# A change to a kernel

A Trainium2 kernel in raw Bass. Each change is traced through the code before it is run; then its result is given, and at the end why.

## The inputs

From the reference program:

~~~python
kernel_name = 'mk_gnn_resnorm_d2_gnn_r8_3e3e88'
~~~

The reference program's inputs, by name, type and shape:

~~~text
x: float32 [6250, 256]
src: int32 [200000]
dst: int32 [200000]
edge_attr_64: float32 [200000, 64]
edge_weight: float32 [200000]
L0_gnn_W_edge: float32 [64, 64]
L0_gnn_W_n2m: float32 [128, 256]
L0_gnn_Wq: float32 [128, 128]
L0_gnn_bq: float32 [128]
L0_gnn_Wk: float32 [128, 128]
L0_gnn_bk: float32 [128]
L0_gnn_Wv: float32 [128, 128]
L0_gnn_bv: float32 [128]
L0_gnn_We: float32 [128, 64]
L0_gnn_Wskip: float32 [128, 128]
L0_gnn_bskip: float32 [128]
L0_gnn_Wbeta: float32 [1, 384]
L0_gnn_W_m2n: float32 [256, 128]
L1_gnn_wq: float32 [256, 256]
L1_gnn_bq: float32 [256]
L1_gnn_wk: float32 [256, 256]
L1_gnn_bk: float32 [256]
L1_gnn_wv: float32 [256, 256]
L1_gnn_bv: float32 [256]
L1_gnn_ws: float32 [256, 256]
L1_gnn_bs: float32 [256]
L1_gnn_we: float32 [1, 1]
L1_gnn_be: float32 [1]
L1_gnn_g1: float32 [256]
L1_gnn_b1: float32 [256]
L1_gnn_g2: float32 [256]
L1_gnn_b2: float32 [256]
L1_gnn_w_ff1: float32 [256, 512]
L1_gnn_b_ff1: float32 [512]
L1_gnn_w_ff2: float32 [512, 256]
L1_gnn_b_ff2: float32 [256]
~~~

## The kernel

This version passes the check below. Parts that the changes do not touch are left out, as marked.

~~~python
from contextlib import ExitStack
import numpy as np
import concourse.bass as bass
from concourse import mybir
F32, BF16, I32 = mybir.dt.float32, mybir.dt.bfloat16, mybir.dt.int32
ALU = mybir.AluOpType
ACT = mybir.ActivationFunctionType
ENGINE = mybir.EngineType
AX = mybir.AxisListType
P = 128
N, E, D = 6250, 200000, 256
DM, DR, HEADS = 128, 64, 4
OUTC = DM // HEADS
NW = -(-N // P)
NP = NW * P
JT = 4
SUPER = JT * P
NS = -(-E // SUPER)
# ... lines 19 to 21 left out
NC = -(-(NS + NW - 1) // CH)
NPAIR = NC * CH
SG = -(-NS // P)
# ... lines 25 to 27 left out
OHS = 4
LEAD = 5
SUMMED = (((), (), (0,), (1, 2), (3,), (4, 5), (6,), (7,)),
          ((), (), (0,), (1,), (2, 3), (4,), (5, 6), (7,)))
ONE_HOTS = ((), (), (2, 3), (4,), (5, 6), (7,), (), ())
SLOTS = 2 * CH
# ... lines 34 to 39 stand in the diff
        eng.wait_ge(sem, value)
def stand_by(eng, gate, sem, value):
    if isinstance(value, int):
        after(eng, sem, value)
    else:
        eng.wait_ge(sem, value)
        eng.sem_inc(gate, 1)
def build(nc, a, out):
    ctx = ExitStack()
    with ctx:
        def sb(name, shape, dt=F32):
            return ctx.enter_context(nc.sbuf_tensor(name, shape, dt))
        def sem(name):
            return ctx.enter_context(nc.semaphore(name))
# ... lines 54 to 56 left out
        q0_d = dram("q0_d", (NW, P, DM))
        xr_d = dram("xr_d", (NW, P, DM))
# ... lines 59 to 63 left out
        ident = sb("ident", [P, P])
        iota_row = sb("iota_row", [P, P])
        iota_col = sb("iota_col", [P, 1])
        ones = sb("ones", [P, P])
        tri = sb("tri", [P, P])
# ... lines 69 to 73 left out
        w_n2m = sb("w_n2m", [P, 2, DM])
        w_qkvs = sb("w_qkvs", [P, 4 * DM])
        b_qkvs = sb("b_qkvs", [P, 4 * DM])
        w_edge = sb("w_edge", [DR, DR])
        w_et = sb("w_et", [DR, DM])
        w_c = sb("w_c", [P, DM])
        w_beta = sb("w_beta", [P, 3, DM])
        w_gate = sb("w_gate", [P, 2, DM])
# ... lines 82 to 93 left out
        sched = sb("sched", [P, SG, 3], I32)
        sched_w = sb("sched_w", [P, SG, 3], I32)
        sched_f = sb("sched_f", [P, SG, 3])
        n_win = sb("n_win", [P, SG])
        d_win = sb("d_win", [P, SG])
        start = sb("start", [P, SG])
        base_tab = sb("base_tab", [P, NPAIR])
        node_tab = sb("node_tab", [P, NPAIR])
        keep_tab = sb("keep_tab", [P, NPAIR])
        pair_tab = sb("pair_tab", [1, NPAIR, 4], I32)
        land_tab = sb("land_tab", [1, NPAIR, 2], I32)
        slot_tab = sb("slot_tab", [1, NPAIR], I32)
        start_tab = sb("start_tab", [1, SG * P], I32)
        src_all = sb("src_all", [P, NS * JT], I32)
        last_pair = sb("last_pair", [P, 4])
        last_int = sb("last_int", [1, P], I32)
        ps = ctx.enter_context(nc.psum_tensor("ps", [P, 8, 512], F32))
# ... lines 111 to 113 left out
        pair_no, t_of, w_of = [dst_row[b][:, 0:NPAIR].bitcast(F32) for b in range(3)]
        row_i, slot_i, even_i = (dst_row[3][0:1, 0:NPAIR], ea[0][0:1, 0:NPAIR].bitcast(I32),
                                 ea[1][0:1, 0:NPAIR].bitcast(I32))
        fresh, rest = ea[2][:, 0:NPAIR], ea[3][:, 0:NPAIR]
# ... lines 118 to 126 left out
        begun = oh_space[:, 0:SG * NPAIR].rearrange("p (g n) -> p g n", g=SG)
# ... lines 128 to 141 left out
        full = sb("full", [P, P])
# ... lines 143 to 159 left out
        msg_space = sb("msg", [P, OHS * JT * (DM + HEADS)])
        msg = [msg_space[:, b * JT * (DM + HEADS):(b + 1) * JT * (DM + HEADS)].rearrange("p (j n) -> p j n", j=JT)
               for b in range(OHS)]
        stepped = msg_space[:, 0:SG * NPAIR].rearrange("p (g n) -> p g n", g=SG)
# ... lines 164 to 166 left out
        def slot_buffers(*shape):
            bufs = []
            for b in range(U):
# ... lines 170 to 172 left out
                bufs.append(buf.rearrange("p (k n) -> p k n", n=shape[1]) if len(shape) == 2 else buf)
            return bufs
        def norm_buffers():
            return [slot_buffers(n) for n in (6, 2, 1, 1)]
        nrow, nacc, nsum, nres = slot_buffers(D), slot_buffers(D + 1), slot_buffers(D + 1), slot_buffers(D + 1)
        nT, nT2, nden = slot_buffers(4, P), slot_buffers(4, P), slot_buffers(HEADS)
        shared = list(used)
# ... lines 180 to 190 stand in the diff
        s_cst = sem("constants_and_windows_ready")
        s_start = sem("starts_ready")
        s_begun = sem("begun_and_last_ready")
        s_pairs = sem("pairs_and_last_ready")
        s_tab = sem("tables_ready")
        s_wcp, s_wc = sem("edge_weight_product"), sem("edge_weight_ready")
        s_phase = sem("phase_done")
        phases = [0]
        def end_phase(eng, n):
            eng.drain().then_inc(s_phase, 1)
            eng.wait_ge(s_phase, 5 * n)
# ... lines 202 to 209 left out
        def window(ap, w):
            return ap[bass.ds(w, 1)].rearrange("o p c -> (o p) c")
        def node_rows(ap, w):
            return ap[bass.ds(w * P, P), :]
        def slots(name):
            return [sem(f"{name}{b}") for b in range(U)]
        n0 = dict(load=slots("n0_loaded"), store=slots("n0_stored"), m=sem("n0_m"), mT=sem("n0_mT"),
                  big=sem("n0_projected"), kv=sem("n0_biased"))
        loaded = slots("n_loaded")
        n1 = dict(load=loaded, store=slots("n1_stored"), z=sem("n1_gate_sum"), en=sem("n1_gate_exp"),
                  mix=sem("n1_mixed"), tp=sem("n1_mixedT"), tc=sem("n1_mixedT_copied"), y=sem("n1_out"),
                  x1=sem("n1_x1"), xt=sem("n1_x1T"), xc=sem("n1_x1T_copied"),
                  q=sem("n1_qT"), qc=sem("n1_qT_copied"), qk=sem("n1_qk"), high=sem("n1_high"), low=sem("n1_low"), split=sem("n1_split"))
        def turns(b):
            return -(-(NW - b) // U)
        def loaded2(b, k):
            return 48 * (turns(b) + k)
        n2 = dict(load=loaded, store=slots("n2_stored"), mean=sem("n2_attention"), tp=sem("n2_T"),
# ... lines 228 to 231 left out
        roots2 = [(sem(f"n2_var{r}"), sem(f"n2_rstd{r}")) + tuple(bufs) for r, bufs in enumerate((norm_att, norm_ffn, norm_end))]
        def edge_sems(n):
# ... lines 234 to 236 left out
            s = {x: sem(f"l{n}_{x}") for x in names if n == 0 or x not in ("e", "added")}
            for x in ("gathered", "stored"):
                s[x] = [sem(f"l{n}_{x}{b}") for b in range(2)]
            return s
        s_l = [edge_sems(0), edge_sems(1)]
        for x in ("ld_row", "ld_q", "ld_ea"):
            s_l[0][x] = s_l[1][x] = [sem(f"{x}{b}") for b in range(PLACES)]
        s_kept = sem("sources_loaded_indices_kept")
        s_idx = [sem(f"ld_idx{st}") for st in range(CH)]
# ... lines 246 to 248 left out
        L0, L1 = Layer(), Layer()
        L0.s, L0.H, L0.D, L0.table, L0.q_d, L0.acc_d, L0.AW = s_l[0], HEADS, DM, kv_d, q0_d, acc0_d, DM + HEADS
        L1.s, L1.H, L1.D, L1.table, L1.q_d, L1.acc_d, L1.AW = s_l[1], 1, D, x1_d, q1_d, acc1_d, D + 1
        L0.oht, L0.qw = [b[:, 0:SUPER] for b in place], [b[:, SUPER:SUPER + DM] for b in place]
        L1.oht = [b[:, 0:HB].bitcast(BF16) for b in place]
        L1.qw = [b[:, HB:HB + 3 * (D + 1) // 2 + 1].bitcast(BF16)[:, 0:3 * (D + 1)] for b in place]
        L0.rows, L1.rows = kv_rows, x1_rows
        L0.summed, L1.summed = SUMMED
        L0.idx_before, L1.idx_before = 0, 16 * NC
        L0.loads_before, L1.loads_before = 0, 16 * NPAIR // PLACES
        L0.idx_sem, L1.idx_sem = s_idx, [s_idx[0]] * CH
        for L in (L0, L1):
            L.R = NI * L.H
        def chunks(eng, emit):
            emit(0, 0, True, False)
            for c in range(1, NC):
                emit(c, c % 2, True, True)
            emit(NC, NC % 2, False, True)
        def loads_done(L, c, st):
# ... lines 268 to 286 stand in the diff
                return ps[:, 2 * b, :]
            return ps[:, 2 * b:2 * b + 2, :].rearrange("p k n -> p (k n)")
        def e_ps(b):
            return ps[:, 2 * b + 1, :]
        def agg_ps(L, b):
            return ps[:, 4 + b, 0:L.AW]
        turn_ps = ps[:, 6, :]
        arr_ps, back_ps, so_ps = ps[:, 7, 0:P], ps[:, 7, P:P + 2 * NI], ps[:, 6, 3 * P:3 * P + HEADS]
# ... lines 295 to 329 stand in the diff
                def free_idx(c):
                    wait(s["masked"], c - 1)
                def load_idx(c, par, steps):
                    for st in steps:
                        wait(s_idx[st], 16 * c)
                        t = sp.value_load(pair_tab[0:1, CH * c + st, 0:1])
                        sp.dma_start(idx[par][:, st, :], a["idx"][bass.ds(t, 1)].rearrange("o p c -> (o p) c"))\
                          .then_inc(s_idx[st], 16)
                def keep_idx(c, par):
                    for st in range(CH):
                        wait(s_idx[st], 16 * (c + 1))
                    sp.dma_start(window(idx_d, c), idx[par][:, :, :].rearrange("p s j -> p (s j)")).then_inc(s_kept, 16)
                def load_idx_chunk(c, par):
                    wait(s_idx[0], L.idx_before + 16 * c)
                    sp.dma_start(idx[par][:, :, :].rearrange("p s j -> p (s j)"), window(idx_d, c)).then_inc(s_idx[0], 16)
# ... lines 345 to 370 left out
                def emit(c, par, scores, sums):
# ... lines 372 to 381 left out
                    for st in range(CH):
# ... lines 383 to 385 left out
                        if st == (1 if L is L0 else 2) and not last:
                            free_idx(c + 1)
                            if L is L0:
                                wait(s_kept, 16 * (c + 1))
# ... lines 390 to 396 left out
                for b in range(2):
                    sp.wait_ge(s["stored"][b], 16 * NPAIR // 2)
                sp.wait_ge(s_kept, 16 * (NC + 1))
            edge_loads(L0)
            end_phase(sp, 2)
            def n1_load(w, b, k):
                wait(n1["x1"], w - U + 1)
                sp.dma_start(nacc[b][:, 0:L0.AW], window(acc0_d, sp.value_load(last_int[0:1, bass.ds(w, 1)]))).then_inc(n1["load"][b], 16)
                sp.dma_start(nxr[b][:, :], window(xr_d, w)).then_inc(n1["load"][b], 16)
                sp.dma_start(nrow[b][:, :], node_rows(a["x"], w)).then_inc(n1["load"][b], 16)
            def n1_store_x1(w, b, k):
                wait(n1["x1"], w + 1)
                sp.dma_start(node_rows(x1_d, w), nres[b][:, 0:D]).then_inc(n1["store"][b], 16)
            def n1_store_q(w, b, k):
                wait(n1["split"], w + 1)
                sp.dma_start(window(q1_d, w).rearrange("p (k n) -> p k n", k=3), nq[b][:, :, :])\
# ... lines 413 to 419 stand in the diff
            def n2_load(w, b, k):
                wait(n2["tp"], w - U + 1)
                wait(n2["skip"], w - U + 1)
                wait(n2["load"][b], loaded2(b, k))
                sp.dma_start(nacc[b][:, :], window(acc1_d, sp.value_load(last_int[0:1, bass.ds(w, 1)]))).then_inc(n2["load"][b], 16)
                sp.dma_start(nrow[b][:, :], node_rows(x1_d, w)).then_inc(n2["load"][b], 16)
            def n2_load_again(w, b, k):
                wait(roots2[2][0], w - U + 1)
                wait(n2["load"][b], loaded2(b, k) + 32)
                sp.dma_start(nagain[b][:, :], node_rows(x1_d, w)).then_inc(n2["load"][b], 16)
            def n2_store(w, b, k):
                wait(n2["res"], w + 1)
                sp.dma_start(node_rows(out, w), nres[b][:, 0:D]).then_inc(n2["store"][b], 16)
            pipeline(sp, (n2_load, -2), (n2_load_again, 1), (n2_store, 6))
            for b in range(U):
                sp.wait_ge(n2["store"][b], 16 * turns(b))
        @block.gpsimd
        def _(pool):
# ... lines 438 to 440 left out
            pool.drain().then_inc(s_iota, 1)
# ... lines 442 to 470 left out
            for h in (HEADS, 1):
                pool.affine_select(out=sel_j[h][:, :], in_=sel_j[h][:, :], compare_op=ALU.is_ge, fill=0.0, base=h - 1,
                                   pattern=[[h, NI]], channel_multiplier=-1)
# ... lines 474 to 480 stand in the diff
                s = L.s
                summed = s["msg" if L is L0 else "agg"]
                starts = {}
                for t in range(NS):
# ... lines 485 to 491 stand in the diff
                    after(pool, s["gathered"][t % 2], 64 * (t // 2))
                    for j in range(JT):
                        pool.indirect_dma_start(
                            out=L.rows[:, t % SLOTS, j, 0:D], out_offset=None, in_=L.table,
                            in_offset=bass.IndirectOffsetOnAxis(ap=src_all[:, t * JT + j:t * JT + j + 1], axis=0))\
# ... lines 497 to 505 left out
            def n1_split(w, b, k):
# ... lines 507 to 509 left out
                pool.tensor_tensor(nq[b][:, 2, :], nlow[b][:, :], nq[b][:, 1, :], ALU.subtract).then_inc(n1["split"], 1)
# ... lines 511 to 516 left out
            def n2_skip(w, b, k):
                pool.wait_ge(n2["load"][b], loaded2(b, k) + 32)
                after(pool, roots2[0][0], w - U + 1)
                pool.tensor_tensor(nskip[b][:, :], nrow[b][:, :], rows1[:, BS, :], ALU.add).then_inc(n2["skip"], 1)
            def n2_x2_bias(w, b, k):
                pool.wait_ge(n2["x2"], w + 1)
                after(pool, roots2[1][0], w - U + 1)
                pool.tensor_tensor(nup[b][:, :], nx2[b][:, :], rows1[:, BF2, :], ALU.add).then_inc(n2["up"], 1)
            def n2_x1_bias(w, b, k):
                pool.wait_ge(n2["load"][b], loaded2(b, k + 1))
                pool.tensor_tensor(nagain[b][:, :], nagain[b][:, :], rows1[:, B2, :], ALU.add).then_inc(n2["end"], 1)
            pipeline(pool, (n2_skip, -1), (n2_x1_bias, 4), (n2_x2_bias, 2), (root(roots2[1]), 4), (root(roots2[0]), 1),
# ... lines 529 to 549 stand in the diff
                def spread_nodes(c, st):
                    c, st = c + st // CH, st % CH
                    g = CH * c + st
# ... lines 553 to 571 left out
                def messages(c, par, st):
                    wait(s["agg"], CH * c + st - OHS + 1)
                    act.activation(msg[st % OHS][:, :, :].rearrange("p j (h c) -> p j h c", h=HEADS)[:, :, :, OUTC],
                                   prob[par][:, st * JT:(st + 1) * JT, :], ACT.Copy).then_inc(s["msgp"], 1)
                def store(c, st):
# ... lines 577 to 579 left out
                    act.dma_start(window(L.acc_d, g), acc[st % ACCS][:, 0:L.AW]).then_inc(s["stored"][b], 16)
# ... lines 581 to 664 left out
            def n1_high(w, b, k):
                wait(n1["qk"], w + 1)
                act.activation(nq[b][:, 0, :], ps[:, 2 * b, 0:D + 1], ACT.Copy, scale=D ** -0.5).then_inc(n1["high"], 1)
# ... lines 668 to 685 left out
            pipeline(act, (n2_T, 0), (n2_gelu, 3), (n2_x2T, 2))
        @block.vector
        def _(v):
            v.wait_ge(s_iota, 1)
            v.tensor_scalar(ident[:, :], iota_row[:, :], iota_col[:, 0:1], None, ALU.is_equal)
# ... lines 691 to 777 stand in the diff
                slot = {}
                def first_node(c, par):
                    v.wait_ge(s["ld_row"][0], loads_done(L, c, 0))
                    v.tensor_tensor(rel_first[par][0:H, :], dst_row[0][0:H, 0:1], base_tab[0:H, bass.ds(CH * c, 1)],
                                    ALU.subtract).then_inc(s["first"], 1)
                def add_edges(c, par, st):
                    b = st % 2
                    kv = held(kv_rows, slot[CH * c + st]).rearrange("p j (m n) -> p j m n", m=2)
                    v.wait_ge(s["landed"], CH * c + st + 1)
                    v.wait_ge(s["e"], CH * c + st + 1)
                    v.tensor_tensor(kv, kv, e_ps(b).rearrange("p (j n) -> p j n", j=JT).unsqueeze(2)
                                    .to_broadcast([P, JT, 2, DM]), ALU.add).then_inc(s["added"], 1)
# ... lines 790 to 809 left out
                def mask(c, par):
                    for st in range(CH if L is L0 else 1):
                        v.wait_ge(L.idx_sem[st], L.idx_before + 16 * (c + 1))
                    dst = idx[par][:, :, 0:JT]
# ... lines 814 to 843 left out
                def scan_tiles(c, par):
# ... lines 845 to 850 left out
                    ends = (fwd[0:R, P - 1:P], bwd[0:R, 0:1], pen_r[0:R, 0:1], carry_r[0:R, 0:1])
# ... lines 852 to 882 left out
                def subtract(c, par):
# ... lines 884 to 1001 left out
            def n1_mean(w, b, k):
                v.wait_ge(n1["load"][b], 48 * (k + 1))
# ... lines 1004 to 1017 left out
            def n1_mix(w, b, k):
# ... lines 1019 to 1023 left out
                v.scalar_tensor_tensor(mixed[b], more_x[b], nz[b][:, 5:6], mean[b], ALU.mult, ALU.add)\
                 .then_inc(n1["mix"], 1)
            def n1_residual(w, b, k):
                v.wait_ge(n1["y"], w + 1)
# ... lines 1028 to 1034 stand in the diff
                v.wait_ge(n1["high"], w + 1)
                after(v, n1["split"], w - U + 1)
                v.scalar_tensor_tensor(nlow[b][:, :], ps[:, 2 * b, 0:D + 1], D ** -0.5, nq[b][:, 0, :],
                                       ALU.mult, ALU.subtract).then_inc(n1["low"], 1)
                yield
            pipeline(v, [(n1_norm, 3), (n1_mix, 1), (n1_mean, 0), (n1_residual, 2), (n1_low, 4)])
# ... lines 1041 to 1043 left out
            def n2_weights(w, b, k):
                v.wait_ge(n2["load"][b], loaded2(b, k) + 32)
# ... lines 1046 to 1048 left out
            def n2_mean(w, b, k):
                v.tensor_scalar(nsum[b][:, :], nacc[b][:, :], nden[b][:, 1:2], None, ALU.mult).then_inc(n2["mean"], 1)
# ... lines 1051 to 1070 left out
            def n2_norm2(w, b, k):
# ... lines 1072 to 1076 left out
                v.scalar_tensor_tensor(nend[b][:, :], nffn[b][:, :], rstd[b][:, 0:1], nagain[b][:, :], ALU.mult, ALU.add)
                yield from moments(nend[b][:, :], b, roots2[2])
            def n2_norm3(w, b, k):
                after(v, n2["store"][b], 16 * k)
                normal(nres[b][:, 0:D], nend[b][:, :], w, b, roots2[2]).then_inc(n2["res"], 1)
                yield
# ... lines 1083 to 1121 stand in the diff
                slot = {}
                def edge_keys(c, st):
                    c, st = c + st // CH, st % CH
                    g, b = CH * c + st, st % 2
                    if L is L0:
                        after(pe, s["added"], g - 1)
# ... lines 1128 to 1146 left out
                def bias_products(par, st):
                    if L is L1:
                        for j in range(JT):
                            n = st * JT + j
                            i = mm(qb_ps[par][:, 3 * n:3 * (n + 1)], L.oht[st % PLACES][:, j * P:(j + 1) * P],
                                   L.qw[st % PLACES][:, D::D + 1])
# ... lines 1153 to 1176 stand in the diff
                    pe.wait_ge(s["msg"], g + 1)
                    pe.wait_ge(s["msgp"], g + 1)
                    after(pe, s["acc"], g - 1)
                    summed = msg[st % OHS] if L is L0 else held(x1_rows, slot.pop(g))
                    for j in range(JT):
                        i = mm(agg_ps(L, b), oh[:, st % OHS, j, :], summed[:, j, :], j == 0, j == JT - 1)
# ... lines 1183 to 1260 left out
            def n2_T(w, b, k):
                pe.wait_ge(n2["mean"], w + 1)
                for m in range(4):
                    part = nsum[b] if m < 2 else nrow[b]
# ... lines 1265 to 1276 left out
            def n2_up(w, b, k):
                pe.wait_ge(n2["xc"], w + 1)
                for f in range(4):
                    for m in range(2):
                        i = mm(ps[:, 2 * b + 1, f * P:(f + 1) * P], w_f1[:, m, f * P:(f + 1) * P], nT[b][:, m, :],
                               m == 0, m == 1)
                i.then_inc(n2["u"], 1)
            def n2_down(w, b, k):
                pe.wait_ge(n2["g"], w + 1)
                for m in range(4):
# ... lines 1287 to 1293 stand in the diff
    def arr(v):
        return np.asarray(v)
    def halves(m):
        m = arr(m)
        return m.reshape(-1, P, m.shape[1]).transpose(1, 0, 2)
    x, src, dst = arr(x), arr(src), arr(dst)
# ... lines 1300 to 1308 left out
    before = np.full(EP, -1, dst.dtype)
# ... lines 1310 to 1312 left out
    sched = np.zeros((SG * P, 3), dst.dtype)
# ... lines 1314 to 1319 left out
    sched = sched.reshape(SG, P, 3).transpose(1, 0, 2)
    k1t = np.concatenate([arr(w["L1_gnn_wk"]).T, arr(w["L1_gnn_bk"])[:, None]], axis=1)
    arrays = {
        "xT": xp.T.reshape(2, P, NP).transpose(1, 0, 2), "x": xp, "idx": idx, "src": tiles(padded(src, 0)).transpose(1, 0, 2).reshape(P, NS * JT), "dst_row": dstp.reshape(NS, SUPER),
# ... lines 1324 to 1344 left out
~~~

## The check

Each version is built for the chip and then run in the instruction-level simulator with its race detector on. The run must end, and the outputs must be finite and agree with the reference within bounds. A version can fail by a data race, a semaphore race, a deadlock, NaN or inf, wrong values, a read of memory that it has not written, or a refusal by the build. The simulator fills memory that was never written with NaN and refuses most reads of bytes that still belong to an earlier tile.

## Change 1, to the kernel above

~~~diff
--- before.py
+++ after.py
@@ -34,6 +34,7 @@
 NO_NODE = 1 << 20
 BY_DVE = 2
 U = 4
+AT_COUNTS, AT_STARTS, AT_PAIRS, AT_LAST = 6, 14, 26, 38
 EPS = 1e-5
 def after(eng, sem, value):
     if not (isinstance(value, int) and value <= 0):
@@ -180,11 +181,16 @@
         nx, nh, nbig, nxr, nlow, nz = (slot_buffers(2, P), slot_buffers(D), slot_buffers(4 * DM), slot_buffers(DM),
                                        slot_buffers(D + 1), slot_buffers(8))
         norm_x1 = norm_buffers()
+        LB = 3
+        late = [msg_space[:, b * 640:(b + 1) * 640] for b in range(LB)]
+        lx = [t[:, 0:2 * P].rearrange("p (k n) -> p k n", n=P) for t in late]
+        lT, lq, lxr = [[t[:, k * P:(k + 1) * P] for t in late] for k in (2, 3, 4)]
         nq = [msg_space[:, b * 512:b * 512 + 512].bitcast(BF16)[:, 0:3 * (D + 1)].rearrange("p (k n) -> p k n", k=3) for b in range(U)]
         used[:] = shared
         nskip, natt, nx2, nup, nffn, nagain, nend = [slot_buffers(D) for _ in range(7)]
         norm_att, norm_ffn, norm_end = norm_buffers(), norm_buffers(), norm_buffers()
         s_w = sem("weights_loaded")
+        s_w0 = sem("first_weights_loaded")
         s_sched = sem("sched_loaded")
         s_iota = sem("iotas_ready")
         s_zst = sem("zeros_stored")
@@ -268,19 +274,27 @@
             return L.loads_before + 16 * (CH // PLACES * c + st // PLACES + 1)
         def more(c, st):
             return not (isinstance(c, int) and CH * c + st >= NPAIR)
-        def pipeline(eng, *items):
+        def late_turns(b):
+            return -(-(NW - b) // LB)
+        def late_loads(b, k):
+            return 16 * (turns(b) + k + 1)
+        def stored1(b, k):
+            return 32 * ((late_turns(b) if b < LB else 0) + k)
+        def pipeline(eng, *items, between=(), bufs=U):
             def step(n):
+                for part in between[n] if n in between else ():
+                    part()
                 for item in items:
                     at = []
                     for stage, lag in item if isinstance(item, list) else [item]:
                         if 0 <= n - lag < NW:
-                            k, b = divmod(n - lag, U)
+                            k, b = divmod(n - lag, bufs)
                             at.append(stage(n - lag, b, k))
                     while isinstance(item, list) and at:
                         at = [stage for stage in at if next(stage, "ended") != "ended"]
                         eng.drain()
             lags = [lag for item in items for stage, lag in (item if isinstance(item, list) else [item])]
-            for n in range(min(0, *lags), NW + max(lags)):
+            for n in range(min([0] + lags), NW + max(lags)):
                 step(n)
         def q_ps(L, b):
             if L.H == HEADS:
@@ -295,35 +309,45 @@
         qb_ps = [ps[:, 7, 208 + 3 * NI * b:208 + 3 * NI * (b + 1)] for b in range(2)]
         @block.sync
         def _(sp):
-            gate = sem("sp_gate")
             def wait(s, value):
-                stand_by(sp, gate, s, value)
-            sp.dma_start(sched[:, :, :], a["sched"]).then_inc(s_sched, 16)
+                after(sp, s, value)
+            first_loads = [
+                (w_n2m[:, :, :], a["w_n2m"]), (w_qkvs[:, :], a["w_qkvs"]),
+                (b_qkvs[:, :], a["b_qkvs"].partition_broadcast(P)),
+            ]
+            for dst, src in first_loads:
+                sp.dma_start(dst, src).then_inc(s_w0, 16)
+            assert len(first_loads) == N_FIRST
             loads = [
-                (w_n2m[:, :, :], a["w_n2m"]), (w_qkvs[:, :], a["w_qkvs"]), (w_edge[:, :], a["w_edge"]),
+                (w_edge[:, :], a["w_edge"]),
                 (w_et[:, :], a["w_et"]), (w_m2n[:, :], a["w_m2n"]), (w_q1[:, :, :], a["w_q1"]), (b_q1[:, :], a["b_q1"]),
                 (w_k1t[:, :, :], a["w_k1t"]), (w_v1[:, :, :], a["w_v1"]), (w_s1[:, :, :], a["w_s1"]),
                 (w_f1[:, :, :], a["w_f1"]), (b_f1[:, :], a["b_f1"]), (w_f2[:, :, :], a["w_f2"]),
-                (b_qkvs[:, :], a["b_qkvs"].partition_broadcast(P)),
                 (w_beta[:, :, :].rearrange("p k n -> p (k n)"), a["w_beta"].partition_broadcast(P)),
                 (rows1[:, :, :].rearrange("p k n -> p (k n)"), a["rows1"].partition_broadcast(P)),
                 (we_be[:, :], a["we_be"].partition_broadcast(P)),
             ]
-            for dst, src in loads:
-                sp.dma_start(dst, src).then_inc(s_w, 16)
-            assert len(loads) == N_WEIGHTS
-            sp.dma_start(src_all[:, :], a["src"]).then_inc(s_kept, 16)
+            def other_loads():
+                sp.dma_start(sched[:, :, :], a["sched"]).then_inc(s_sched, 16)
+                sp.dma_start(src_all[:, :], a["src"]).then_inc(s_kept, 16)
+                for dst, src in loads:
+                    sp.dma_start(dst, src).then_inc(s_w, 16)
+                assert len(loads) == N_WEIGHTS
             def n0_load(w, b, k):
                 wait(n0["m"], w - U + 1)
                 sp.dma_start(nx[b][:, :, :], a["xT"][:, :, bass.ds(w * P, P)]).then_inc(n0["load"][b], 16)
-            def n0_store_q(w, b, k):
-                wait(n0["kv"], w + 1)
-                sp.dma_start(window(q0_d, w), nbig[b][:, 0:DM]).then_inc(n0["store"][b], 16)
-            pipeline(sp, (n0_load, -3), (n0_store_q, 1))
-            for b in range(U):
-                sp.wait_ge(n0["store"][b], 48 * turns(b))
+            pipeline(sp, (n0_load, -3), between={1: [other_loads]})
+            sp.wait_ge(s_tab, 1)
+            def late_load(w, b, k):
+                wait(n0["m"], NW + w - LB + 1 if w >= LB else 0)
+                sp.dma_start(lx[b], a["xT"][:, :, bass.ds(w * P, P)]).then_inc(n0["load"][b], 16)
+            def late_store(w, b, k):
+                wait(n0["kv"], NW + w + 1)
+                sp.dma_start(window(q0_d, w), lq[b]).then_inc(n1["store"][b], 16)
+            pipeline(sp, (late_load, -2), (late_store, 1), bufs=LB)
+            for b in range(LB):
+                sp.wait_ge(n1["store"][b], 32 * late_turns(b))
             sp.wait_ge(s_zst, 32)
-            sp.wait_ge(s_tab, 1)
             end_phase(sp, 1)
             def edge_loads(L):
                 s = L.s
@@ -413,7 +437,7 @@
                   .then_inc(n1["store"][b], 16)
             pipeline(sp, (n1_load, -1), (n1_store_x1, 3), (n1_store_q, 4))
             for b in range(U):
-                sp.wait_ge(n1["store"][b], 32 * turns(b))
+                sp.wait_ge(n1["store"][b], stored1(b, turns(b)))
             end_phase(sp, 3)
             edge_loads(L1)
             end_phase(sp, 4)
@@ -474,7 +498,10 @@
             pool.drain().then_inc(s_iota, 1)
             pool.dma_start(acc0_d[NPAIR], zero_rows[:, 0:L0.AW]).then_inc(s_zst, 16)
             pool.dma_start(acc1_d[NPAIR], zero_rows[:, 0:L1.AW]).then_inc(s_zst, 16)
-            end_phase(pool, 1)
+            pool.drain().then_inc(s_phase, 1)
+            for b in range(U):
+                pool.wait_ge(n0["store"][b], 16 * turns(b))
+            pool.wait_ge(s_tab, 1)
             pool.wait_ge(s_kept, 16)
             gate = sem("pool_gate")
             def gathers(L):
@@ -485,7 +512,7 @@
                     if t % 8 == LEAD - 1:
                         k = t - LEAD + 1
                         starts.update(zip(range(k, k + 8), load_row(ENGINE.Pool, start_tab[0:1, k:k + 8], 0, NPAIR)))
-                    if t >= LEAD:
+                    if t >= (SLOTS if L is L0 else LEAD):
                         stand_by(pool, gate, s["score"], starts[t - LEAD + 1])
                     if t >= SLOTS:
                         stand_by(pool, gate, summed, starts.pop(t - SLOTS + 1))
@@ -529,21 +556,28 @@
                      (root(roots2[2]), 5))
         @block.scalar
         def _(act):
-            gate = sem("act_gate")
             def wait(s, value):
-                stand_by(act, gate, s, value)
-            act.wait_ge(s_iota, 2)
-            act.wait_ge(s_wcp, 1)
-            act.activation(w_c[0:DR, :], ps[0:DR, 7, 0:DM], ACT.Copy).then_inc(s_wc, 1)
+                after(act, s, value)
+            def edge_weight():
+                act.wait_ge(s_iota, 2)
+                act.wait_ge(s_wcp, 1)
+                act.activation(w_c[0:DR, :], ps[0:DR, 7, 0:DM], ACT.Copy).then_inc(s_wc, 1)
             def n0_messagesT(w, b, k):
                 wait(n0["m"], w + 1)
                 wait(n0["big"], w - U + 1)
-                act.activation(nT[b][:, 0, :], ps[:, 2 * b, 0:P], ACT.Copy).then_inc(n0["mT"], 1)
+                act.activation(nT[b][:, 0, :], ps[:, b, 0:P], ACT.Copy).then_inc(n0["mT"], 1)
             def n0_store_kv(w, b, k):
                 wait(n0["kv"], w + 1)
                 act.dma_start(node_rows(kv_d, w), nres[b][:, 0:2 * DM]).then_inc(n0["store"][b], 16)
-                act.dma_start(window(xr_d, w), nxr[b][:, :]).then_inc(n0["store"][b], 16)
-            pipeline(act, (n0_messagesT, 0), (n0_store_kv, 1))
+            pipeline(act, (n0_messagesT, 0), (n0_store_kv, 2), between={AT_LAST: [edge_weight]})
+            def late_messagesT(w, b, k):
+                wait(n0["m"], NW + w + 1)
+                wait(n0["big"], NW + w - LB + 1)
+                act.activation(lT[b], ps[:, b, 0:P], ACT.Copy).then_inc(n0["mT"], 1)
+            def late_store_xr(w, b, k):
+                wait(n0["kv"], NW + w + 1)
+                act.dma_start(window(xr_d, w), lxr[b]).then_inc(n1["store"][b], 16)
+            pipeline(act, (late_messagesT, 0), (late_store_xr, 2), bufs=LB)
             end_phase(act, 1)
             def edge(L):
                 s = L.s
@@ -691,87 +725,97 @@
             v.tensor_scalar(tri[:, :], iota_row[:, :], iota_col[:, 0:1], None, ALU.is_gt)
             v.memset(ones[:, :], 1.0)
             v.drain().then_inc(s_cst, 1)
-            v.wait_ge(s_sched, 16)
-            v.tensor_scalar(sched_w[:, :, :], sched[:, :, :], 7, None, ALU.arith_shift_right)
-            v.drain()
-            v.tensor_copy(sched_f[:, :, :], sched_w[:, :, :])
-            v.drain()
-            v.tensor_tensor(n_win[:, :], sched_f[:, :, 1], sched_f[:, :, 0], ALU.subtract)
-            v.tensor_tensor(d_win[:, :], sched_f[:, :, 0], sched_f[:, :, 2], ALU.subtract)
-            v.drain()
-            v.tensor_scalar(n_win[:, :], n_win[:, :], 1.0, None, ALU.add)
-            v.tensor_scalar(d_win[:, :], d_win[:, :], -1.0, None, ALU.add)
-            v.drain().then_inc(s_cst, 1)
-            v.wait_ge(s_start, 1)
-            v.tensor_copy(start[:, :], ps[:, 0, 0:SG])
-            v.drain()
-            for gcol in range(SG):
-                v.tensor_scalar(begun[:, gcol, :], pair_no[:, :], start[:, gcol:gcol + 1], None, ALU.is_ge)
-                v.tensor_scalar(stepped[:, gcol, :], pair_no[:, :], start[:, gcol:gcol + 1], d_win[:, gcol:gcol + 1],
-                                ALU.is_ge, ALU.mult)
-            v.drain().then_inc(s_begun, 1)
-            v.wait_ge(s_pairs, 1)
-            v.tensor_scalar(t_of[:, :], ps[:, 1, 0:NPAIR], -1.0, float(NS - 1), ALU.add, ALU.min)
-            v.tensor_tensor(w_of[:, :], pair_no[:, :], ps[:, 2, 0:NPAIR], ALU.add)
-            v.drain()
-            v.tensor_scalar(w_of[:, :], w_of[:, :], float(NW), None, ALU.min)
-            v.drain()
-            v.tensor_copy(start_tab[0:1, :], ps[0:1, 4, 0:SG * P])
-            v.tensor_scalar(base_tab[:, :], w_of[:, :], float(P), None, ALU.mult)
-            v.tensor_scalar(node_tab[:, :], w_of[:, :], float(P), iota_col[:, 0:1], ALU.mult, ALU.add)
-            v.memset(keep_tab[:, 0:1], 0.0)
-            v.tensor_tensor(keep_tab[:, 1:NPAIR], w_of[:, 1:NPAIR], w_of[:, 0:NPAIR - 1], ALU.is_equal)
-            v.tensor_scalar(begun[:, 0, :], w_of[:, :], iota_col[:, 0:1], None, ALU.is_le)
-            v.tensor_scalar(begun[:, 1, :], w_of[:, :], iota_col[:, 0:1], None, ALU.is_equal)
-            v.drain()
-            v.tensor_reduce(last_pair[:, 0:2], begun[:, 0:2, :], AX.X, ALU.add)
-            v.drain()
-            v.tensor_scalar(last_pair[:, 2:3], last_pair[:, 0:1], float(-1 - NPAIR), None, ALU.add)
-            v.tensor_scalar(last_pair[:, 1:2], last_pair[:, 1:2], 1.0, None, ALU.min)
-            v.drain()
-            v.tensor_tensor(last_pair[:, 3:4], last_pair[:, 2:3], last_pair[:, 1:2], ALU.mult)
-            v.drain()
-            v.tensor_scalar(last_pair[:, 0:1], last_pair[:, 3:4], float(NPAIR), None, ALU.add)
-            v.drain().then_inc(s_begun, 1)
-            v.wait_ge(s_pairs, 2)
-            v.tensor_copy(last_int[:, :], ps[0:1, 3, 0:P])
-            v.drain().then_inc(s_tab, 1)
-            v.wait_ge(s_iota, 2)
-            t0, new = t_of[0:1, :], fresh[0:1, :]
-            v.tensor_copy(pair_tab[0:1, :, 0], t0)
-            v.tensor_scalar(pair_tab[0:1, :, 1], w_of[0:1, :], float(NW - 1), None, ALU.min)
-            v.memset(fresh[0:1, 0:1], 0.0)
-            v.tensor_tensor(fresh[0:1, 1:NPAIR], t_of[0:1, 1:NPAIR], t_of[0:1, 0:NPAIR - 1], ALU.is_equal)
-            v.tensor_scalar(rest[0:1, :], t0, -1.0, float(NS), ALU.mult, ALU.add)
-            v.tensor_copy(row_i, t0)
-            v.drain()
-            v.tensor_tensor(new, new, rest[0:1, :], ALU.mult)
-            v.tensor_scalar(slot_i, row_i, SLOTS - 1, None, ALU.bitwise_and)
-            v.tensor_scalar(even_i, row_i, 1, None, ALU.arith_shift_right)
-            v.drain()
-            v.tensor_tensor(pair_tab[0:1, :, 2], t0, new, ALU.add)
-            v.tensor_copy(slot_tab[0:1, :], slot_i)
-            v.tensor_scalar(land_tab[0:1, :, 0], even_i, 64.0, 64.0, ALU.mult, ALU.add)
-            v.tensor_scalar(row_i, row_i, 1.0, None, ALU.add)
-            v.drain()
-            v.tensor_scalar(row_i, row_i, 1, None, ALU.arith_shift_right)
-            v.drain()
-            v.tensor_scalar(land_tab[0:1, :, 1], row_i, 64.0, 64.0, ALU.mult, ALU.max)
-            v.drain()
-            v.wait_ge(s_w, 16 * N_WEIGHTS)
-            v.tensor_tensor(w_gate[:, 0, :], w_beta[:, 0, :], w_beta[:, 2, :], ALU.add)
-            v.tensor_tensor(w_gate[:, 1, :], w_beta[:, 1, :], w_beta[:, 2, :], ALU.subtract)
+            def window_counts():
+                v.wait_ge(s_sched, 16)
+                v.tensor_scalar(sched_w[:, :, :], sched[:, :, :], 7, None, ALU.arith_shift_right)
+                v.drain()
+                v.tensor_copy(sched_f[:, :, :], sched_w[:, :, :])
+                v.drain()
+                v.tensor_tensor(n_win[:, :], sched_f[:, :, 1], sched_f[:, :, 0], ALU.subtract)
+                v.tensor_tensor(d_win[:, :], sched_f[:, :, 0], sched_f[:, :, 2], ALU.subtract)
+                v.drain()
+                v.tensor_scalar(n_win[:, :], n_win[:, :], 1.0, None, ALU.add)
+                v.tensor_scalar(d_win[:, :], d_win[:, :], -1.0, None, ALU.add)
+                v.drain().then_inc(s_cst, 1)
+            def starts_of_steps():
+                v.wait_ge(s_start, 1)
+                v.tensor_copy(start[:, :], ps[:, 7, P:P + SG])
+                v.drain()
+                for gcol in range(SG):
+                    v.tensor_scalar(begun[:, gcol, :], pair_no[:, :], start[:, gcol:gcol + 1], None, ALU.is_ge)
+                    v.tensor_scalar(stepped[:, gcol, :], pair_no[:, :], start[:, gcol:gcol + 1], d_win[:, gcol:gcol + 1],
+                                    ALU.is_ge, ALU.mult)
+                v.drain().then_inc(s_begun, 1)
+            def pairs_of_steps():
+                v.wait_ge(s_pairs, 1)
+                v.tensor_scalar(t_of[:, :], ps[:, 5, 0:NPAIR], -1.0, float(NS - 1), ALU.add, ALU.min)
+                v.tensor_tensor(w_of[:, :], pair_no[:, :], ps[:, 6, 0:NPAIR], ALU.add)
+                v.drain()
+                v.tensor_scalar(w_of[:, :], w_of[:, :], float(NW), None, ALU.min)
+                v.drain()
+                v.tensor_copy(start_tab[0:1, :], ps[0:1, 4, 0:SG * P])
+                v.tensor_scalar(base_tab[:, :], w_of[:, :], float(P), None, ALU.mult)
+                v.tensor_scalar(node_tab[:, :], w_of[:, :], float(P), iota_col[:, 0:1], ALU.mult, ALU.add)
+                v.memset(keep_tab[:, 0:1], 0.0)
+                v.tensor_tensor(keep_tab[:, 1:NPAIR], w_of[:, 1:NPAIR], w_of[:, 0:NPAIR - 1], ALU.is_equal)
+                v.tensor_scalar(begun[:, 0, :], w_of[:, :], iota_col[:, 0:1], None, ALU.is_le)
+                v.tensor_scalar(begun[:, 1, :], w_of[:, :], iota_col[:, 0:1], None, ALU.is_equal)
+                v.drain()
+                v.tensor_reduce(last_pair[:, 0:2], begun[:, 0:2, :], AX.X, ALU.add)
+                v.drain()
+                v.tensor_scalar(last_pair[:, 2:3], last_pair[:, 0:1], float(-1 - NPAIR), None, ALU.add)
+                v.tensor_scalar(last_pair[:, 1:2], last_pair[:, 1:2], 1.0, None, ALU.min)
+                v.drain()
+                v.tensor_tensor(last_pair[:, 3:4], last_pair[:, 2:3], last_pair[:, 1:2], ALU.mult)
+                v.drain()
+                v.tensor_scalar(last_pair[:, 0:1], last_pair[:, 3:4], float(NPAIR), None, ALU.add)
+                v.drain().then_inc(s_begun, 1)
+            def last_pairs():
+                v.wait_ge(s_pairs, 2)
+                v.tensor_copy(last_int[:, :], ps[0:1, 4, 0:P])
+                v.wait_ge(s_iota, 2)
+                t0, new = t_of[0:1, :], fresh[0:1, :]
+                v.tensor_copy(pair_tab[0:1, :, 0], t0)
+                v.tensor_scalar(pair_tab[0:1, :, 1], w_of[0:1, :], float(NW - 1), None, ALU.min)
+                v.memset(fresh[0:1, 0:1], 0.0)
+                v.tensor_tensor(fresh[0:1, 1:NPAIR], t_of[0:1, 1:NPAIR], t_of[0:1, 0:NPAIR - 1], ALU.is_equal)
+                v.tensor_scalar(rest[0:1, :], t0, -1.0, float(NS), ALU.mult, ALU.add)
+                v.tensor_copy(row_i, t0)
+                v.drain()
+                v.tensor_tensor(new, new, rest[0:1, :], ALU.mult)
+                v.tensor_scalar(slot_i, row_i, SLOTS - 1, None, ALU.bitwise_and)
+                v.tensor_scalar(even_i, row_i, 1, None, ALU.arith_shift_right)
+                v.drain()
+                v.tensor_tensor(pair_tab[0:1, :, 2], t0, new, ALU.add)
+                v.tensor_copy(slot_tab[0:1, :], slot_i)
+                v.tensor_scalar(land_tab[0:1, :, 0], even_i, 64.0, 64.0, ALU.mult, ALU.add)
+                v.tensor_scalar(row_i, row_i, 1.0, None, ALU.add)
+                v.drain()
+                v.tensor_scalar(row_i, row_i, 1, None, ALU.arith_shift_right)
+                v.drain()
+                v.tensor_scalar(land_tab[0:1, :, 1], row_i, 64.0, 64.0, ALU.mult, ALU.max)
+                v.drain().then_inc(s_tab, 1)
+            def gate_weights():
+                v.wait_ge(s_w, 16 * N_WEIGHTS)
+                v.tensor_tensor(w_gate[:, 0, :], w_beta[:, 0, :], w_beta[:, 2, :], ALU.add)
+                v.tensor_tensor(w_gate[:, 1, :], w_beta[:, 1, :], w_beta[:, 2, :], ALU.subtract)
+            v.wait_ge(s_w0, 16 * N_FIRST)
             v.tensor_scalar(b_qkvs[:, 0:DM], b_qkvs[:, 0:DM], OUTC ** -0.5, None, ALU.mult)
             v.drain()
             def n0_bias(w, b, k):
                 v.wait_ge(n0["big"], w + 1)
-                after(v, n0["store"][b], 48 * k)
-                proj = ps[:, 2 * b + 1, :]
-                v.scalar_tensor_tensor(nbig[b][:, 0:DM], proj[:, 0:DM], OUTC ** -0.5, b_qkvs[:, 0:DM], ALU.mult, ALU.add)
-                v.tensor_tensor(nres[b][:, 0:2 * DM], proj[:, DM:3 * DM], b_qkvs[:, DM:3 * DM], ALU.add)
-                v.tensor_tensor(nxr[b][:, :], proj[:, 3 * DM:4 * DM], b_qkvs[:, 3 * DM:4 * DM], ALU.add)\
+                after(v, n0["store"][b], 16 * k)
+                v.tensor_tensor(nres[b][:, 0:2 * DM], ps[:, b, P:P + 2 * DM], b_qkvs[:, DM:3 * DM], ALU.add)\
                  .then_inc(n0["kv"], 1)
-            pipeline(v, (n0_bias, 1))
+            pipeline(v, (n0_bias, 1), between={AT_COUNTS: [window_counts], AT_STARTS: [starts_of_steps], AT_PAIRS: [pairs_of_steps],
+                                               AT_LAST: [last_pairs, gate_weights]})
+            def late_bias(w, b, k):
+                v.wait_ge(n0["big"], NW + w + 1)
+                after(v, n1["store"][b], 32 * k)
+                proj = ps[:, b, P:P + 2 * DM]
+                v.scalar_tensor_tensor(lq[b], proj[:, 0:DM], OUTC ** -0.5, b_qkvs[:, 0:DM], ALU.mult, ALU.add)
+                v.tensor_tensor(lxr[b], proj[:, DM:2 * DM], b_qkvs[:, 3 * DM:4 * DM], ALU.add).then_inc(n0["kv"], 1)
+            pipeline(v, (late_bias, 1), bufs=LB)
             end_phase(v, 1)
             def edge(L):
                 s, H, R = L.s, L.H, L.R
@@ -1028,7 +1072,7 @@
                 v.tensor_tensor(nh[b][:, :], nrow[b][:, :], ps[:, 2 * b + 1, 0:D], ALU.add)
                 yield from moments(nh[b][:, :], b, roots1[0])
             def n1_norm(w, b, k):
-                after(v, n1["store"][b], 32 * k)
+                after(v, n1["store"][b], stored1(b, k) if k else 0)
                 normal(nres[b][:, 0:D], nh[b][:, :], w, b, roots1[0]).then_inc(n1["x1"], 1)
                 yield
             def n1_low(w, b, k):
@@ -1083,39 +1127,55 @@
             pipeline(v, [(n2_forward, 4), (n2_mean, 0), (n2_norm1, 2), (n2_norm2, 5), (n2_norm3, 6), (n2_weights, -1), (n2_attended, 1)])
         @block.tensor
         def _(pe):
-            gate = sem("pe_gate")
             def mm(out_, lhsT, rhs, first=True, last=True):
                 return pe.matmul(out_, lhsT=lhsT, rhs=rhs, start=first, stop=last)
-            pe.wait_ge(s_cst, 2)
-            for gcol in range(SG):
-                for m in range(gcol + 1):
-                    i = mm(ps[:, 0, gcol:gcol + 1], tri[:, :] if m == gcol else ones[:, :], n_win[:, m:m + 1],
-                           m == 0, m == gcol)
-            i.then_inc(s_start, 1)
-            pe.wait_ge(s_begun, 1)
-            for gcol in range(SG):
-                mm(ps[0:1, 4, gcol * P:(gcol + 1) * P], start[:, gcol:gcol + 1], ident[:, :])
-            for bank, part in ((1, begun), (2, stepped)):
+            def window_counts():
+                pe.wait_ge(s_cst, 2)
                 for gcol in range(SG):
-                    i = mm(ps[:, bank, 0:NPAIR], ones[:, :], part[:, gcol, :], gcol == 0, gcol == SG - 1)
-            i.then_inc(s_pairs, 1)
-            pe.wait_ge(s_w, 16 * N_WEIGHTS)
-            mm(ps[0:DR, 7, 0:DM], w_edge[:, :], w_et[:, :]).then_inc(s_wcp, 1)
-            pe.wait_ge(s_begun, 2)
-            mm(ps[0:1, 3, 0:P], last_pair[:, 0:1], ident[:, :]).then_inc(s_pairs, 1)
-            pe.wait_ge(s_tab, 1)
-            pe.wait_ge(s_wc, 1)
+                    for m in range(gcol + 1):
+                        i = mm(ps[:, 7, P + gcol:P + gcol + 1], tri[:, :] if m == gcol else ones[:, :], n_win[:, m:m + 1],
+                               m == 0, m == gcol)
+                i.then_inc(s_start, 1)
+            def pairs_of_steps():
+                pe.wait_ge(s_begun, 1)
+                for gcol in range(SG):
+                    mm(ps[0:1, 4, gcol * P:(gcol + 1) * P], start[:, gcol:gcol + 1], ident[:, :])
+                for bank, part in ((5, begun), (6, stepped)):
+                    for gcol in range(SG):
+                        i = mm(ps[:, bank, 0:NPAIR], ones[:, :], part[:, gcol, :], gcol == 0, gcol == SG - 1)
+                i.then_inc(s_pairs, 1)
+            def last_pairs():
+                pe.wait_ge(s_w, 16 * N_WEIGHTS)
+                mm(ps[0:DR, 7, 0:DM], w_edge[:, :], w_et[:, :]).then_inc(s_wcp, 1)
+                pe.wait_ge(s_begun, 2)
+                mm(ps[0:1, 4, 0:P], last_pair[:, 0:1], ident[:, :]).then_inc(s_pairs, 1)
             def n0_messages(w, b, k):
                 pe.wait_ge(n0["load"][b], 16 * (k + 1))
-                after(pe, n0["mT"], w - U + 1)
+                after(pe, n0["kv"], w - U + 1)
                 for m in range(2):
-                    i = mm(ps[:, 2 * b, 0:P], w_n2m[:, m, :], nx[b][:, m, :], m == 0, m == 1)
+                    i = mm(ps[:, b, 0:P], w_n2m[:, m, :], nx[b][:, m, :], m == 0, m == 1)
                 i.then_inc(n0["m"], 1)
             def n0_project(w, b, k):
                 pe.wait_ge(n0["mT"], w + 1)
-                after(pe, n0["kv"], w - U + 1)
-                mm(ps[:, 2 * b + 1, :], nT[b][:, 0, :], w_qkvs[:, :]).then_inc(n0["big"], 1)
-            pipeline(pe, (n0_messages, 0), (n0_project, 1))
+                mm(ps[:, b, P:P + 2 * DM], nT[b][:, 0, :], w_qkvs[:, DM:3 * DM]).then_inc(n0["big"], 1)
+            pe.wait_ge(s_w0, 16 * N_FIRST)
+            pipeline(pe, (n0_messages, 0), (n0_project, 1),
+                     between={AT_COUNTS + 2: [window_counts], AT_PAIRS - 2: [pairs_of_steps], AT_LAST: [last_pairs]})
+            pe.wait_ge(s_tab, 1)
+            pe.wait_ge(s_wc, 1)
+            def late_messages(w, b, k):
+                pe.wait_ge(n0["load"][b], late_loads(b, k))
+                after(pe, n0["kv"], NW + w - LB + 1)
+                for m in range(2):
+                    i = mm(ps[:, b, 0:P], w_n2m[:, m, :], lx[b][:, m, :], m == 0, m == 1)
+                i.then_inc(n0["m"], 1)
+            def late_project(w, b, k):
+                pe.wait_ge(n0["mT"], NW + w + 1)
+                for m in (0, 3):
+                    at = P + m % 2 * DM
+                    i = mm(ps[:, b, at:at + DM], lT[b], w_qkvs[:, m * DM:(m + 1) * DM])
+                i.then_inc(n0["big"], 1)
+            pipeline(pe, (late_messages, 0), (late_project, 1), bufs=LB)
             end_phase(pe, 1)
             def edge(L):
                 s, H, R = L.s, L.H, L.R
@@ -1153,24 +1213,24 @@
                         if st != 1:
                             i.then_inc(s["q"], 1)
                 def turn(c):
-                    stand_by(pe, gate, s["masked"], c + 1)
+                    after(pe, s["masked"], c + 1)
                     sc = biased[:, :, 0:H].rearrange("p n h -> p (n h)") if H == HEADS else biased[:, :, 0]
                     pn = pen[:, :, 0:H].rearrange("p n h -> p (n h)") if H == HEADS else pen[:, :, 0]
                     pe.transpose(turn_ps[0:R, 0:P], sc, ident[:, :])
                     pe.transpose(turn_ps[0:R, P:2 * P], pn, ident[:, :]).then_inc(s["turned"], 1)
                 def arrange(c):
-                    stand_by(pe, gate, s["ends"], c + 1)
+                    after(pe, s["ends"], c + 1)
                     mm(arr_ps[0:H, :], sel_h[H][0:R, :], spread[0:R, :, :].rearrange("p m n -> p (m n)"))\
                         .then_inc(s["arranged"], 1)
                 def carry_back(c):
-                    stand_by(pe, gate, s["carries"], c + 1)
+                    after(pe, s["carries"], c + 1)
                     mm(back_ps[0:R, :], sel_ht[H][0:H, 0:R], carry[0:H, :, :].rearrange("p m n -> p (m n)"))\
                         .then_inc(s["spreadback"], 1)
                 def turn_back(c):
-                    stand_by(pe, gate, s["full"], c + 1)
+                    after(pe, s["full"], c + 1)
                     pe.transpose(turn_ps[:, 2 * P:2 * P + R], full[0:R, :], ident[0:R, 0:R]).then_inc(s["fullT"], 1)
                 def shrink_first(c):
-                    stand_by(pe, gate, s["so_in"], c + 1)
+                    after(pe, s["so_in"], c + 1)
                     mm(so_ps[:, 0:H], first_oh[0:H, :], shrink_d[0:H, 0:H]).then_inc(s["so"], 1)
                 def back(c, par, st):
                     g, b = CH * c + st, st % 2
@@ -1287,7 +1347,8 @@
                     i = mm(ps[:, 2 * b, 0:D], nT2[b][:, m, :], w_f2[:, m, :], m == 0, m == 3)
                 i.then_inc(n2["f"], 1)
             pipeline(pe, (n2_T, 0), (n2_up, 3), (n2_lin, 0), (n2_down, 3), (n2_x2T, 2))
-N_WEIGHTS = 17
+N_WEIGHTS = 14
+N_FIRST = 3
 def kernel(x, src, dst, edge_attr_64, edge_weight, **w):
     import concourse.bacc as bacc
     from concourse.bass_utils import run_bass_kernel_spmd
~~~

### Trace

1. Hunks in order.
 - Constants `AT_*` are added.
 - `late`, `lx`, `lT`, `lq`, `lxr` are carved from `msg_space`; semaphore `s_w0` is new.
 - `pipeline` gains `between` and `bufs`; `late_turns`, `late_loads`, `stored1` are helpers.
 - SP: `sched`, `src_all` and 14 weights load at step 1; late loads go on `n0["load"][b]`, late stores on `n1["store"][b]`.
 - Pool: the phase-1 wait becomes waits on `n0["store"]` and `s_tab`; the L0 score wait starts at t = 16.
 - ACT and DVE: n0 handles k and v only; a late pass handles q and xr; table work is spread over steps 6, 14, 26, 38.
 - `n1_norm` uses `stored1`.
 - PE: banks 0-3 hold n0, 4-7 the tables; the late pass uses banks 0-2; `stand_by` becomes `after`.

2. Numbers. NW = ceil(6250/128) = 49, so windows run 0..48. NS = 391, SG = 4. `turns(0)` = 13, `turns(1..3)` = 12. `late_turns` = 17, 16, 16.

3. Do the interleaved table steps deadlock? DVE step 6 waits `s_sched`, which SP issues at its step 1 without depending on DVE. PE step 8 waits `s_cst` 2, given at DVE step 6; PE gets to step 8 needing kv 4 for messages(7). DVE step 14 needs `s_start` from PE step 8. PE step 24 needs `s_begun` 1 from DVE step 14; DVE step 26 needs PE step 24. PE step 38 needs `s_begun` 2 from DVE step 26, and DVE step 38 needs `s_pairs` 2 from PE step 38. ACT step 38 waits `s_wcp`, which PE step 38 gives before messages(38). Every wait points backwards, so there is no cycle.

4. Table banks. Bank 7 columns 128:132 are read by DVE before `s_begun` 1; PE writes bank 7 columns 0:128 at step 38, after its step 24 waited on that. Bank 4 is rewritten at step 38 after `s_begun` 2, which follows a drain after the `start_tab` copy. The four start groups in bank 7 run one after another; `first_mm` clears bits and keeps data, as the Trainium skill's PSUM page states. These uses are ordered.

5. `stepped` against `late`. `stepped` covers 4 × NPAIR columns of `msg_space`, `late` covers 1920. SP waits `sp.wait_ge(s_tab, 1)` before the first late load, and `s_tab` follows `s_pairs` 2, which follows PE's reads of `stepped`. Closed. Where `slot_buffers` lies is left out.

6. Pool runs ahead of phase 1. It waits `n0["store"][b]` at 16·turns(b), so every row of `kv_d` is written and the n0 buffers are finished with. `start_tab` is covered by `s_tab`, `src_all` by `s_kept`. Starts are loaded at t = 4 and t = 12, so `starts[12]` at t = 16 exists. The second `s_phase` increment of Pool needs scores that only exist after the others passed phase 1. This holds.

7. Late stores. `late_bias` waits `n1["store"][b]` ≥ 32k, the full sum of SP's and ACT's stores; SP waits 32·late_turns(b) before phase 1 ends. `stored1(b, k)` starts from that, with 0 for b = 3. Counts agree.

8. Late loads on `n0["load"][b]`: can two DMAs be in flight on one semaphore? In the n0 part, `wait(n0["m"], w - U + 1)` means window w−4 on the same b was already waited on by PE before load w is issued. Load 48 (b = 0, k = 12) is issued once m ≥ 45. The next SP lines are `sp.wait_ge(s_tab, 1)` and late_load(0), whose wait is `NW + w - LB + 1 if w >= LB else 0`, that is 0, which `after` skips.

9. Does `s_tab` supply the missing order? It is incremented at DVE step 38, before bias(37). PE messages(41) needs kv 38, which is bias(37). So m ≥ 45 already implies `s_tab`; the wait adds nothing about loads 45 to 48. Late_load(0) therefore goes out on `n0["load"][0]` while load 48 may still be in flight.

10. The waits concerned. PE messages(48) does `pe.wait_ge(n0["load"][b], 16 * (k + 1))` = 208. Before these two DMAs the count is 192; load 48 adds 16 and late_load(0) adds 16, to 224. The value 208 can be reached by a mixture, for example 8 from each. The Trainium skill's DMA page says completion is not FIFO per issuing engine and that two DMAs in flight on one semaphore make such a wait pass before the first has landed. So 208 does not prove `nx[0]` is filled. Load 45 with late_load(1) and load 46 with late_load(2) stand the same way: SP only knows messages up to window 44 are done. The waits in `n2_load` and `n2_load_again` on their own load semaphore are the discipline missing here.

11. Late PSUM bank 0. `after(pe, n0["kv"], NW + w - LB + 1)` gives 47 for w = 0. Window 48 sits in bank 48 % 4 = 0, and its `n0_bias` raises kv to 49. So late_messages(0) writes `ps[:, 0, 0:P]` while DVE may still read `ps[:, 0, P:P + 2 * DM]`. That is a bank conflict. For w = 1 and 2 the last users of the banks are windows 45 and 46, covered by kv 48 and 49.

12. Remaining places. `min([0] + lags)` equals the old bound. `stand_by` with an integer was already `after`; values in left-out lines are not visible. `n0["big"]` waits NW + w − 2 guard `lT`, whose first use is fresh. `N_WEIGHTS` = 14: w_edge to w_f2 are 11 (w_edge, w_et, w_m2n, w_q1, b_q1, w_k1t, w_v1, w_s1, w_f1, b_f1, w_f2), plus 3 broadcasts; it agrees.

13. Weighing. Two faults sit at the seam between the n0 part and the late part. The semaphore one is met first: late_load(0) is issued right after load 48, and the wait for 208 precedes messages(48). The bank 0 conflict comes later, after project(48). The forecast is a semaphore race on `n0["load"]`, with the bank conflict on bank 0 as the nearest alternative.

Verdict before the run: it fails with a semaphore race (chance of passing: 5 in 100).

### Result

The version failed with a semaphore race.

~~~text
SemaphoreRace: SP (I-167) increments semaphore 114:n0_loaded1 from 192 to 208 and is not ordered after PE (I-120626)'s wait for it >= 192, which can be met by SP (I-158) (incremented it to 192) and also by this update: on hardware the wait may pass after either.
~~~

## Trying a fix

Step 10 found it: `n0_loaded1` is `n0["load"][1]`, I-158 load 45, I-167 `late_load(1)`, and PE I-120626 the wait for 192 in `n0_messages(45)`. SP must first wait for the earlier loads' full count. Step 11's bank 0 wait, 47 instead of 49, needs mending too.

~~~diff
--- before.py
+++ after.py
@@ -341,4 +341,5 @@
             def late_load(w, b, k):
                 wait(n0["m"], NW + w - LB + 1 if w >= LB else 0)
+                wait(n0["load"][b], late_loads(b, k) - 16)
                 sp.dma_start(lx[b], a["xT"][:, :, bass.ds(w * P, P)]).then_inc(n0["load"][b], 16)
             def late_store(w, b, k):
@@ -1166,5 +1167,5 @@
             def late_messages(w, b, k):
                 pe.wait_ge(n0["load"][b], late_loads(b, k))
-                after(pe, n0["kv"], NW + w - LB + 1)
+                after(pe, n0["kv"], NW + max(w - LB + 1, 0))
                 for m in range(2):
                     i = mm(ps[:, b, 0:P], w_n2m[:, m, :], lx[b][:, m, :], m == 0, m == 1)
~~~

Each late load now follows every earlier increment of its semaphore: SP waits for 208, 192 and 192 at k = 0, which the n0 loads alone supply. PE waits for kv 49 before reusing bank 0, and `n0_bias(48)` needs nothing from the late pass, so no deadlock is added. The remaining risk lies in left-out lines: Pool now gathers before phase 1 ends, and the placement of `kv_rows` and `zero_rows` is not printed. A pass is likely. Chance of passing: 82 in 100.

The patched version passed the check.

The run confirms that both waits together pass; neither was tested alone, and nothing ran on a chip. The load wait cures the race, but late load 0 can no longer be in flight beside n0 load 48, and for k ≥ 1 the wait adds nothing. "SP must first wait for the earlier loads' full count" is too strong: `late_load` could wait for `n0["m"]` ≥ 49, 46 and 47 at w = 0, 1 and 2.

## Why change 1 failed

On a semaphore raised by equal DMA increments, an increment that a wait did not count is safe only when it is ordered after that wait or after the increments that the wait counted. This is settled; the Trainium skill's DMA page gives the reason, as two DMAs in flight can fill one count together. Before the change no second pass used these semaphores, and `wait(n0["m"], w - U + 1)` put each load after PE's previous wait on the same b. A chip could be harmed too (not run).

The trace in hindsight. The forecast was right. Steps 8 to 10 decided it: the skipped wait, and `s_tab` supplying no order.

Step 13 argues from window 48 and `late_load(0)`, which race in the same way. The message is about window 45 and `late_load(1)`, and PE waits on window 45 before window 48. Step 10 did list that pair as a like case.

Step 11's bank 0 conflict holds in the code: 47 was awaited where `n0_bias` of window 48 gives 49. The patched version waits for 49 there, so it lacks this fault. No run showed the conflict by itself.

To carry over. When a second pass reuses the first pass's load semaphores and PSUM banks with a different buffer count, check that its first trips are ordered after the last use of each bank and, for each semaphore, after the first pass's last wait on it or after the increments which that wait counts, rather than waiting for 0 or for a value counted with the new buffer count.
